# A change to a kernel

A Trainium2 kernel in Tile for eight cores. Each change is traced through the code before it is run; then its result is given, and at the end why.

## The inputs

From the reference program:

~~~python
kernel_name = 'mk_cond_seq_d2_seqx_r4_d69f15'
~~~

The reference program's inputs, by name, type and shape, before any split over the cores:

~~~text
x: bfloat16 [16, 256, 256]
cond_1024: bfloat16 [16, 256]
condB_cfgscale: bfloat16 [16]
L0_cond_norm_in_w: bfloat16 [256]
L0_cond_pre_w: bfloat16 [256, 256]
L0_cond_harm_w: bfloat16 [256, 16]
L0_cond_harm_b: bfloat16 [256]
L0_cond_style_w: bfloat16 [256, 256]
L0_cond_merge_w: bfloat16 [256, 512]
L0_cond_merge_b: bfloat16 [256]
L0_cond_ffn_w1: bfloat16 [1024, 256]
L0_cond_ffn_b1: bfloat16 [1024]
L0_cond_ffn_w2: bfloat16 [256, 1024]
L0_cond_ffn_b2: bfloat16 [256]
L0_cond_norm_out_w: bfloat16 [256]
L1_cond_W_ada: bfloat16 [256, 256]
L1_cond_b_ada: bfloat16 [256]
L1_cond_ln1_g: bfloat16 [256]
L1_cond_ln1_b: bfloat16 [256]
L1_cond_Wqkv: bfloat16 [3072, 256]
L1_cond_qn_g: bfloat16 [64]
L1_cond_qn_b: bfloat16 [64]
L1_cond_kn_g: bfloat16 [64]
L1_cond_kn_b: bfloat16 [64]
L1_cond_Wout: bfloat16 [256, 1024]
L1_cond_mlp_g: bfloat16 [256]
L1_cond_mlp_b: bfloat16 [256]
L1_cond_Wgate: bfloat16 [8, 256]
L1_cond_fc1s: bfloat16 [8, 1024, 256]
L1_cond_b1s: bfloat16 [8, 1024]
L1_cond_fc2s: bfloat16 [8, 256, 1024]
L1_cond_b2s: bfloat16 [8, 256]
~~~

## The kernel

This version passes the check below.

~~~python
import numpy as np
import ml_dtypes
import concourse.bass as bass
from concourse import mybir
from concourse.libnrt import ArmIdentity, get_fabric
F32 = mybir.dt.float32
F16 = mybir.dt.float16
BF = mybir.dt.bfloat16
AF = mybir.ActivationFunctionType
OP = mybir.AluOpType
AX = mybir.AxisListType
ENG = mybir.EngineType
GROUPS = [list(range(8))]
CORES = ("core_a", "core_b", "hbm")
NPASS = 6
CAP = 96
NPC = 2
LAG = 12
def input_shard_spec():
    return {
        "x": (CORES, None, None),
        "cond_1024": (CORES, None),
        "condB_cfgscale": (CORES,),
        "L1_cond_fc1s": (CORES, None, None),
        "L1_cond_fc2s": (CORES, None, None),
    }
def _bf(a):
    return np.ascontiguousarray(a).astype(ml_dtypes.bfloat16)
def _consts():
    p = np.arange(128)
    ident = np.eye(128, dtype=np.float32)
    cent = np.eye(128, dtype=np.float32) - (p[:, None] // 64 == p[None, :] // 64) / 64.0
    T = 256
    fold = np.zeros((T, T), np.float32)
    for t in range(T):
        for w in range(4):
            fold[min(t + w, T - 1), t] += 0.25
    fold = fold.reshape(2, 128, T).transpose(1, 0, 2).reshape(128, 2 * T)
    ones = np.ones((128, 128), np.float32)
    tri = (p[:, None] <= p[None, :]).astype(np.float32)
    sel = np.zeros((128, 16, 32), np.float32)
    selT = np.zeros((32, 16, 128), np.float32)
    for t in range(16):
        for h in range(2):
            sel[h * 64 : h * 64 + 64, t, 2 * t + h] = 1 / 64.0
            selT[2 * t + h, t, h * 64 : h * 64 + 64] = 1.0
    pos = (np.arange(T) / max(1, T - 1)).astype(np.float32)
    kf = np.arange(1, 9, dtype=np.float32)
    ang = (2.0 * np.pi * pos[:, None] * kf[None, :]).astype(np.float32)
    hst = np.stack([np.sin(ang), np.cos(ang)], -1).reshape(T, 16).astype(np.float32)
    hh = np.zeros((128, T), np.float32)
    hh[:16] = hst.T
    cb1 = np.concatenate([ident, fold, ones, hh], 1)
    iob = np.broadcast_to(np.arange(1, 129, dtype=np.float32), (128, 128))
    cb2 = np.concatenate([cent, tri, sel.reshape(128, -1), iob], 1)
    r = (p % 16).astype(np.float64)
    thr0 = (r / 16)[:, None]
    cps = np.stack([-r * 16.0 ** -(k + 1) - 16.0 ** -(k + 1) + (r * 16.0 ** -(k + 2) if k < NPASS - 1 else 0) for k in range(NPASS)], 1)
    steps = np.broadcast_to(16.0 ** -(np.arange(NPASS) + 1.0), (128, NPASS))
    cf = np.concatenate([ident, thr0, cps, steps], 1).astype(np.float32)
    maskr = ((p % 16)[:, None] == np.arange(16)[None, :]).astype(np.float16)
    return _bf(cb1), _bf(cb2), _bf(selT.reshape(32, -1)), np.ascontiguousarray(cf), np.ascontiguousarray(maskr)
def kernel(tc, ins, outs):
    nc = tc.nc
    out = outs[0]
    PE, ACT, DVE, POOL, SP = nc.tensor, nc.scalar, nc.vector, nc.gpsimd, nc.sync
    cb1_np, cb2_np, st_np, cf_np, mr_np = _consts()
    cb1_d = nc.inline_tensor(cb1_np, name="cb1")
    cb2_d = nc.inline_tensor(cb2_np, name="cb2")
    st_d = nc.inline_tensor(st_np, name="selt")
    cf_d = nc.inline_tensor(cf_np, name="cf")
    mr_d = nc.inline_tensor(mr_np, name="maskr")
    with tc.sbuf_pool(name="keep", bufs=1) as kp:
        def K(shape, dt, name):
            return kp.tile(shape, dt, name=name)
        CB1 = K([128, cb1_np.shape[1]], BF, "CB1")
        CB2 = K([128, cb2_np.shape[1]], BF, "CB2")
        CF = K([128, cf_np.shape[1]], F32, "CF")
        MR = K([128, 16], F16, "MR")
        b2all = K([8, 256], BF, "b2all")
        EXPO = K([128, 3], F32, "EXPO")
        E6, E5, ONE = EXPO[:, 0:1], EXPO[:, 1:2], EXPO[:, 2:3]
        ONEH = K([128, 128], F16, "ONEH")
        VB = K([128, 24], F32, "VB")
        B1S = K([128, 64], F32, "B1S")
        tok = K([128, 4, 264], F32, "tok")
        gm = K([128, 4, 8], F32, "gm")
        GR = K([128, 512], F32, "GR")
        WALL = K([128, 8, 4096], BF, "WALL")
        tokn = K([128, 4, 256], BF, "tokn")
        IDB, ONES, HST = CB1[:, 0:128], CB1[:, 640:768], CB1[0:16, 768:1024]
        FOLD = CB1[:, 128:640].rearrange("p (k t) -> p k t", k=2)
        CENT, TRI = CB2[:, 0:128], CB2[:, 128:256]
        SEL = CB2[:, 256:768].rearrange("p (t m) -> p t m", t=16)
        IOTAB = CB2[:, 768 : 768 + CAP]
        IDF, THR0, CPS, STEP = CF[:, 0:128], CF[:, 128:129], CF[:, 129 : 129 + NPASS], CF[:, 129 + NPASS : 129 + 2 * NPASS]
        B1, B2, BADA, LG, LB, MG, MLB = VB[:, 0:8], VB[:, 8:10], VB[:, 10:12], VB[:, 12:14], VB[:, 14:16], VB[:, 16:18], VB[:, 18:20]
        QG, QB, KG = VB[:, 20:21], VB[:, 21:22], VB[:, 22:23]
        fpool = tc.sbuf_pool(name="fr", bufs=1)
        fp = fpool.__enter__()
        fwork = tc.sbuf_pool(name="fw", bufs=2)
        wk = [fwork.__enter__()]
        front = tc.psum_pool(name="ps", bufs=1)
        ps = front.__enter__()
        share = {
            "w1_n": "a", "aT0": "a", "q0": "a", "aT1": "b", "q1": "b", "La0": "c", "k0": "c", "La1": "d", "k1": "d",
            "Lb0": "e", "vS0": "e", "Lb1": "f", "vS1": "f", "wq_n": "g", "oS0": "g", "wk_n": "h", "oS1": "h", "w1T": "i", "oT0": "i",
            "w2T": "j", "oT1": "j", "wv_n": "k", "woT": "k", "f1_n": "l", "wqT": "l", "f2_n": "m", "wkT": "m", "w2_n": "n", "wvT": "n",
            "pre_n": "o", "hn0": "o", "sty_n": "p", "hn1": "p", "gate": "q", "x11": "q",
        }
        def T(shape, dt, name):
            return fp.tile(shape, dt, name=name, tag=share.get(name, name))
        def W(shape, dt, tag, bufs=None):
            return wk[0].tile(shape, dt, name=tag, tag=tag, bufs=bufs)
        def A(shape=(128, 512), dt=F32):
            return ps.tile(list(shape), dt, name="A", tag="A", bufs=7)
        vpa = T([10, 128], BF, "vpa")
        vpb = T([23, 128], BF, "vpb")
        vpc = T([64, 128], BF, "vpc")
        cfgb = T([128, 2], BF, "cfgb")
        wrow = [T([2, 256], BF, f"wrow{b}") for b in range(2)]
        sE = [T([2, 256], BF, f"sE{b}") for b in range(2)]
        b2row = T([1, 264], BF, "b2row")
        harm = T([128, 2, 16], BF, "harm")
        wg_n = T([8, 256], BF, "wg_n")
        SELTt = T([32, 2048], BF, "SELT")
        SELT = SELTt[:].rearrange("p (t m) -> p t m", t=16)
        xt = T([128, 4, 256], BF, "xt")
        def vec(eng, tile_, row, key, n):
            eng.dma_start(out=tile_[row : row + n, :], in_=ins[key][:].rearrange("(c p) -> c p", p=128))
        def row(eng, dst, key):
            eng.dma_start(out=dst, in_=ins[key][:].rearrange("(o d) -> o d", o=1))
        def load_w(eng, name, key, ot, inn, pat="(t p) i -> p t i"):
            t = T([128, ot, inn], BF, name)
            eng.dma_start(out=t[:], in_=ins[key].rearrange(pat, p=128))
            return t
        SP.dma_start(out=xt[:], in_=ins["x"][:, :, :].rearrange("b (j p) d -> p (b j) d", p=128))
        ACT.dma_start(out=CB1[:], in_=cb1_d[:, :])
        ACT.dma_start(out=harm[:], in_=ins["L0_cond_harm_w"].rearrange("(t p) i -> p t i", p=128))
        SP.dma_start(out=vpa[0:4, :], in_=ins["cond_1024"][:, :].rearrange("b (c p) -> (b c) p", p=128))
        vec(ACT, vpa, 4, "L0_cond_norm_in_w", 2)
        vec(SP, vpa, 6, "L0_cond_harm_b", 2)
        pre_n = load_w(SP, "pre_n", "L0_cond_pre_w", 2, 256)
        sty_n = load_w(SP, "sty_n", "L0_cond_style_w", 2, 256)
        vec(POOL, vpa, 8, "L0_cond_norm_out_w", 2)
        POOL.dma_start(out=cfgb[:], in_=ins["condB_cfgscale"][:].partition_broadcast(128))
        for b in range(2):
            row(POOL, wrow[b][1:2, :], "L0_cond_merge_b")
        vec(POOL, vpb, 0, "L0_cond_ffn_b1", 8)
        vec(POOL, vpb, 8, "L0_cond_ffn_b2", 2)
        row(POOL, b2row[0:1, 0:256], "L0_cond_ffn_b2")
        vec(POOL, vpb, 10, "L1_cond_b_ada", 2)
        vec(POOL, vpb, 12, "L1_cond_ln1_g", 2)
        vec(POOL, vpb, 14, "L1_cond_ln1_b", 2)
        vec(POOL, vpb, 16, "L1_cond_mlp_g", 2)
        vec(POOL, vpb, 18, "L1_cond_mlp_b", 2)
        for i, k in enumerate(("qn_g", "qn_b", "kn_g")):
            for h in range(2):
                row(POOL, vpb[20 + i : 21 + i, h * 64 : h * 64 + 64], "L1_cond_" + k)
        mrg_n = load_w(SP, "mrg_n", "L0_cond_merge_w", 2, 512)
        SP.dma_start(out=wg_n[:], in_=ins["L1_cond_Wgate"][:, :])
        w1_n = load_w(SP, "w1_n", "L0_cond_ffn_w1", 8, 256)
        w2_n = load_w(SP, "w2_n", "L0_cond_ffn_w2", 2, 1024)
        ada_n = load_w(SP, "ada_n", "L1_cond_W_ada", 2, 256)
        SP.dma_start(out=CB2[:], in_=cb2_d[:, :])
        qkv_n = []
        for i, nm in enumerate(("wq_n", "wk_n", "wv_n")):
            t_ = T([128, 8, 256], BF, nm)
            SP.dma_start(out=t_[:], in_=ins["L1_cond_Wqkv"][i * 1024 : (i + 1) * 1024, :].rearrange("(t p) i -> p t i", p=128))
            qkv_n.append(t_)
        SP.dma_start(out=SELTt[:], in_=st_d[:, :])
        out_n = load_w(SP, "out_n", "L1_cond_Wout", 2, 1024)
        SP.dma_start(out=vpc[:], in_=ins["L1_cond_b1s"].rearrange("e (c p) -> (e c) p", p=128))
        SP.dma_start(out=b2all[:], in_=ins["L1_cond_b2s"][:, :])
        SP.dma_start(out=CF[:], in_=cf_d[:, :])
        SP.dma_start(out=MR[:], in_=mr_d[:, :])
        f1_n = load_w(SP, "f1_n", "L1_cond_fc1s", 8, 256, "e (t p) i -> p (e t) i")
        f2_n = load_w(SP, "f2_n", "L1_cond_fc2s", 2, 1024, "e (t p) i -> p (e t) i")
        flip = [0]
        def evac(dst, src, eng=None, scale=None, bias=None):
            if eng is None:
                flip[0] ^= 1
                eng = "v" if flip[0] else "s"
            if eng == "v":
                if scale is None and bias is None:
                    DVE.tensor_copy(dst, src)
                elif bias is None:
                    DVE.tensor_scalar(dst, src, scale, None, OP.mult)
                elif scale is None:
                    DVE.tensor_scalar(dst, src, bias, None, OP.add)
                else:
                    DVE.tensor_scalar(dst, src, scale, bias, OP.mult, OP.add)
            else:
                if scale is None and bias is None:
                    ACT.copy(dst, src)
                else:
                    ACT.activation(dst, src, AF.Identity, bias=0.0 if bias is None else bias, scale=1.0 if scale is None else scale)
        def transpose_rows(dst, src, ot, kc, scale=None, rhs=None, t0=0):
            step = 8 if rhs is None else 4
            for c in range(kc):
                for g in range(0, ot, step):
                    n = min(step, ot - g)
                    pt = A([128, n, 128], BF if rhs is None else F32)
                    for i in range(n):
                        blk = src[:, t0 + g + i, c * 128 : (c + 1) * 128]
                        if rhs is None:
                            PE.transpose(pt[:, i, :], blk, IDB)
                        else:
                            PE.matmul(pt[:, i, :], lhsT=blk, rhs=rhs, start=True, stop=True)
                    evac(dst[:, c, g * 128 : (g + n) * 128], pt[:].rearrange("p n o -> p (n o)"), scale=None if scale is None else scale(c))
                    yield
        def transpose_cols(dst, src, kc):
            for g in range(0, kc, 4):
                n = min(4, kc - g)
                pt = A([128, n, 256], BF)
                for i in range(n):
                    for o in range(2):
                        PE.transpose(pt[:, i, o * 128 : (o + 1) * 128], src[:, o, (g + i) * 128 : (g + i + 1) * 128], IDB)
                evac(dst[:, g : g + n, 0:256], pt[:])
                yield
        def rsqrt(dst, src, eps_, op=OP.add, tmp=None):
            tmp = dst if tmp is None else tmp
            if op == OP.max:
                DVE.tensor_scalar(tmp, src, eps_, None, op)
                ACT.activation(tmp, tmp, AF.Ln)
            else:
                ACT.activation(tmp, src, AF.Ln, bias=(E6 if eps_ == 1e-6 else E5)[0 : tmp.shape[0], :])
            ACT.activation(dst, tmp, AF.Exp, scale=-0.5)
        TABLE = "natural_log_exp_and_others"
        ACT.preload_act_table_set(TABLE)
        POOL.memset(ONEH[:], 1.0)
        DVE.memset(EXPO[:, 0:1], 1e-6)
        DVE.memset(EXPO[:, 1:2], 1e-5)
        DVE.memset(EXPO[:, 2:3], 1.0)
        for b in range(2):
            DVE.memset(sE[b][:], 1.0)
        VA = T([128, 10], F32, "VA")
        COND, NIW, HB, NOW = VA[:, 0:4], VA[:, 4:6], VA[:, 6:8], VA[:, 8:10]
        gate = T([128, 2, 256], F32, "gate")
        preT = T([128, 2, 256], BF, "preT")
        styT = T([128, 2, 256], BF, "styT")
        mrgT = T([128, 4, 256], BF, "mrgT")
        w1T = T([128, 2, 1024], BF, "w1T")
        w2T = T([128, 8, 264], BF, "w2T")
        XR = T([128, 2, 264], BF, "XR")
        WGT = XR[:, :, 256:264]
        condT = T([128, 2, 2], BF, "condT")
        tg = T([128, 2, 2], F32, "tg")
        tgR = T([128, 2, 2, 128], BF, "tgR")
        cfgh = T([128, 2], F32, "cfgh")
        omc = T([128, 2], F32, "omc")
        sh = T([128, 2, 2], F32, "sh")
        wqT = T([128, 2, 1024], BF, "wqT")
        wkT = T([128, 2, 1024], BF, "wkT")
        wvT = T([128, 2, 1024], BF, "wvT")
        woT = T([128, 8, 264], BF, "woT")
        FS = T([128, 4096], BF, "FS")
        def prep_gate():
            pv = A([128, 10], BF)
            PE.transpose(pv[:], vpa[:], IDB[0:10, 0:10])
            DVE.tensor_copy(VA[:], pv[:])
            ph = A([16, 256], BF)
            for o in range(2):
                PE.transpose(ph[:, o * 128 : (o + 1) * 128], harm[:, o, :], IDB)
            hwT = T([16, 256], BF, "hwT")
            DVE.tensor_copy(hwT[:], ph[:])
            nhb = T([128, 2], F32, "nhb")
            DVE.tensor_scalar(nhb[:], HB, -1.0, None, OP.mult)
            pg = A([128, 2, 256], F32)
            for c in range(2):
                PE.matmul(pg[:, c, :], lhsT=hwT[:, c * 128 : (c + 1) * 128], rhs=HST, start=True, stop=True)
            for c in range(2):
                ACT.activation(gate[:, c, :], pg[:, c, :], AF.Exp, bias=nhb[:, c : c + 1], scale=-1.0)
            ACT.activation(gate[:], gate[:], AF.Ln, bias=ONE)
            ACT.activation(gate[:], gate[:], AF.Exp, scale=-1.0)
            yield
            yield from transpose_rows(preT, pre_n, 2, 2, scale=lambda c: NIW[:, c : c + 1])
        def prep_target():
            yield from transpose_rows(styT, sty_n, 2, 2)
            DVE.tensor_copy(condT[:].rearrange("p c b -> p b c"), COND.rearrange("p (b c) -> p b c", b=2))
            ptg = A([128, 2, 2], F32)
            for m in range(2):
                for c in range(2):
                    PE.matmul(ptg[:, m, :], lhsT=styT[:, c, m * 128 : (m + 1) * 128], rhs=condT[:, c, :], start=(c == 0), stop=(c == 1))
            DVE.tensor_copy(tg[:], ptg[:])
            tsqb = T([128, 2, 2], BF, "tsqb")
            DVE.tensor_tensor(tsqb[:], tg[:], tg[:], OP.mult)
            pts = A([128, 2], F32)
            for c in range(2):
                PE.matmul(pts[:], lhsT=ONES, rhs=tsqb[:, c, :], start=(c == 0), stop=(c == 1))
            rnt = T([128, 2], F32, "rnt")
            rsqrt(rnt[:], pts[:], 1e-24, OP.max, rnt[:])
            DVE.tensor_scalar(cfgh[:], cfgb[:], 2.0, -2.0, OP.min, OP.max)
            DVE.tensor_scalar(cfgh[:], cfgh[:], 0.5, None, OP.mult)
            DVE.tensor_scalar(omc[:], cfgh[:], -1.0, 1.0, OP.mult, OP.add)
            DVE.scalar_tensor_tensor(rnt[:], rnt[:], -1.0, cfgh[:], OP.mult, OP.mult)
            for b in range(2):
                tgs = W([128, 2], F32, "tgs")
                DVE.tensor_scalar(tgs[:], tg[:, :, b], rnt[:, b : b + 1], None, OP.mult)
                for c in range(2):
                    DVE.tensor_scalar(tgR[:, c, b, :], ONES, tgs[:, c : c + 1], None, OP.mult)
            yield
        def prep_merge():
            yield from transpose_cols(mrgT, mrg_n, 4)
            tgb = T([128, 2, 2], BF, "tgb")
            DVE.tensor_copy(tgb[:], tg[:])
            for b in range(2):
                pr = A([1, 256], F32)
                for c in range(2):
                    PE.matmul(pr[:], lhsT=tgb[:, c, b : b + 1], rhs=mrgT[:, 2 + c, :], start=(c == 0), stop=(c == 1))
                DVE.tensor_copy(wrow[b][0:1, :], pr[:])
            yield
        def prep_ffn():
            yield from transpose_rows(w1T, w1_n, 8, 2, scale=lambda c: NOW[:, c : c + 1])
            pvb = A([128, 23], BF)
            PE.transpose(pvb[:], vpb[:], IDB[0:23, 0:23])
            DVE.tensor_copy(VB[:, 0:23], pvb[:])
            POOL.memset(XR[:], 0.0)
            pw = A([128, 2, 8], BF)
            for c in range(2):
                PE.transpose(pw[:, c, :], wg_n[:, c * 128 : (c + 1) * 128], IDB[0:8, 0:8])
            for c in range(2):
                POOL.tensor_copy(XR[:, c, c * 128 : (c + 1) * 128], IDB)
            DVE.tensor_copy(XR[:, :, 256:264], pw[:])
            yield
        def prep_ffn2():
            yield from transpose_cols(w2T, w2_n, 8)
            pwg = A([128, 8, 8], F32)
            for k in range(8):
                for c in range(2):
                    PE.matmul(pwg[:, k, :], lhsT=w2_n[:, c, k * 128 : (k + 1) * 128], rhs=WGT[:, c, :], start=(c == 0), stop=(c == 1))
            DVE.tensor_copy(w2T[:, :, 256:264], pwg[:])
            b2c = T([128, 2], BF, "b2c")
            DVE.tensor_copy(b2c[:], B2)
            pb2 = A([1, 8], F32)
            for c in range(2):
                PE.matmul(pb2[:], lhsT=b2c[:, c : c + 1], rhs=WGT[:, c, :], start=(c == 0), stop=(c == 1))
            DVE.tensor_copy(b2row[0:1, 256:264], pb2[:])
            yield
        def prep_shift():
            sg = T([128, 2, 2], F32, "sg")
            ACT.activation(sg[:], condT[:], AF.Exp, scale=-1.0)
            DVE.tensor_scalar(sg[:], sg[:], 1.0, None, OP.add)
            DVE.reciprocal(sg[:], sg[:])
            sil = T([128, 2, 2], BF, "sil")
            DVE.tensor_tensor(sil[:], sg[:], condT[:], OP.mult)
            adaT = T([128, 2, 256], BF, "adaT")
            yield from transpose_rows(adaT, ada_n, 2, 2)
            psh = A([128, 2, 2], F32)
            for m in range(2):
                for c in range(2):
                    PE.matmul(psh[:, m, :], lhsT=adaT[:, c, m * 128 : (m + 1) * 128], rhs=sil[:, c, :], start=(c == 0), stop=(c == 1))
            lbb = T([128, 2], F32, "lbb")
            DVE.tensor_tensor(lbb[:], LB, BADA, OP.add)
            for m in range(2):
                DVE.tensor_scalar(sh[:, m, :], psh[:, m, :], lbb[:, m : m + 1], None, OP.add)
            yield
        def prep_qkv():
            yield from transpose_rows(wqT, qkv_n[0], 8, 2, rhs=CENT)
            yield from transpose_rows(wkT, qkv_n[1], 8, 2, rhs=CENT)
            yield from transpose_rows(wvT, qkv_n[2], 8, 2)
        def prep_out():
            yield from transpose_cols(woT, out_n, 8)
            pwo = A([128, 8, 8], F32)
            for k in range(8):
                for c in range(2):
                    PE.matmul(pwo[:, k, :], lhsT=out_n[:, c, k * 128 : (k + 1) * 128], rhs=WGT[:, c, :], start=(c == 0), stop=(c == 1))
            DVE.tensor_copy(woT[:, :, 256:264], pwo[:])
            pvc = A([128, 64], BF)
            PE.transpose(pvc[:], vpc[:], IDB[0:64, 0:64])
            DVE.tensor_copy(B1S[:], pvc[:])
            yield
        def prep_expert():
            yield from transpose_rows(FS[:, 0:2048].rearrange("p (c h) -> p c h", c=2), f1_n, 8, 2)
            yield from transpose_cols(FS[:, 2048:4096].rearrange("p (k d) -> p k d", k=8), f2_n, 8)
            with tc.collective(replica_groups=GROUPS, shared_outs=[WALL[:]], sems=1) as cc:
                i0 = cc.remote_dma_broadcast_einops(WALL[:], FS[:], remote_sem=cc.sems[0], repeat="R p f -> S p R f")
                cc.wait_inc(cc.sems[0], i0, acquire=[WALL[:]])
            yield
        def chain(b):
            ssq, rx = (T([128, 2], F32, f"{n}{b}") for n in ("ssq", "rx"))
            La = T([128, 4, 2, 256], BF, f"La{b}")
            xn, fT, gT, gsq = (La[:, i] for i in range(4))
            for j in range(2):
                jk = W([128, 256], BF, "jk")
                ACT.activation(jk[:], xt[:, 2 * b + j, :], AF.Square, scale=1.0 / 16, accum_out=ssq[:, j : j + 1])
            rsqrt(rx[:], ssq[:], 1e-6)
            for j in range(2):
                DVE.tensor_scalar(xn[:, j, :], xt[:, 2 * b + j, :], rx[:, j : j + 1], None, OP.mult)
            xT = T([128, 2, 256], BF, f"xT{b}")
            px = A([128, 2, 256], BF)
            for c in range(2):
                for j in range(2):
                    PE.transpose(px[:, c, j * 128 : (j + 1) * 128], xt[:, 2 * b + j, c * 128 : (c + 1) * 128], IDB)
            evac(xT[:], px[:], "v")
            yield 1
            pf = A([128, 2, 256])
            for c in range(2):
                for k in range(2):
                    PE.matmul(pf[:, c, :], lhsT=xn[:, k, c * 128 : (c + 1) * 128], rhs=FOLD[:, k, :], start=(k == 0), stop=(k == 1))
            evac(fT, pf[:], "s")
            yield 1
            if b == 0:
                yield from prep_gate()
            pz = A([128, 2, 256])
            for m in range(2):
                for c in range(2):
                    PE.matmul(pz[:, m, :], lhsT=preT[:, c, m * 128 : (m + 1) * 128], rhs=fT[:, c, :], start=(c == 0), stop=(c == 1))
            DVE.tensor_tensor(gT, pz[:], gate[:], OP.mult)
            DVE.tensor_tensor(gsq, gT, gT, OP.mult)
            yield 1
            if b == 0:
                yield from prep_target()
            pd = A([128, 2, 256])
            for c in range(2):
                PE.matmul(pd[:, 0, :], lhsT=tgR[:, c, b, :], rhs=gT[:, c, :], start=(c == 0), stop=(c == 1))
            for c in range(2):
                PE.matmul(pd[:, 1, :], lhsT=ONES, rhs=gsq[:, c, :], start=(c == 0), stop=(c == 1))
            rg = W([128, 256], F32, "rg")
            rsqrt(rg[:], pd[:, 1, :], 1e-24, OP.max, rg[:])
            sc = W([128, 256], F32, "sc")
            DVE.tensor_tensor(sc[:], pd[:, 0, :], rg[:], OP.mult)
            oms = W([128, 256], BF, "oms")
            DVE.tensor_scalar(oms[:], sc[:], omc[:, b : b + 1], None, OP.add)
            DVE.tensor_scalar(sE[b][0:1, :], sc[0:1, :], -1.0, cfgh[0:1, b : b + 1], OP.mult, OP.add)
            Lb = T([128, 4, 2, 256], BF, f"Lb{b}")
            u, y, ysq, hT0 = (Lb[:, i] for i in range(4))
            DVE.tensor_tensor(u, gT, oms[:].rearrange("p (o t) -> p o t", o=1).broadcast_to([128, 2, 256]), OP.mult)
            yield 1
            if b == 0:
                yield from prep_merge()
            py = A([128, 2, 256])
            for m in range(2):
                for c in range(4):
                    PE.matmul(py[:, m, :], lhsT=mrgT[:, c, m * 128 : (m + 1) * 128], rhs=xT[:, c, :] if c < 2 else u[:, c - 2, :], start=(c == 0), stop=False)
                PE.matmul(py[:, m, :], lhsT=wrow[b][:, m * 128 : (m + 1) * 128], rhs=sE[b][:], start=False, stop=True)
            DVE.tensor_copy(y, py[:])
            ACT.activation(ysq, py[:], AF.Square, scale=1.0 / 16)
            pys = A([128, 256])
            for m in range(2):
                PE.matmul(pys[:], lhsT=ONES, rhs=ysq[:, m, :], start=(m == 0), stop=(m == 1))
            ry = W([128, 256], BF, "ry")
            ryf = W([128, 256], F32, "rg")
            rsqrt(ry[:], pys[:], 1e-6, tmp=ryf[:])
            DVE.tensor_tensor(hT0, y, ry[:].rearrange("p (o t) -> p o t", o=1).broadcast_to([128, 2, 256]), OP.mult)
            yield 1
            if b == 0:
                yield from prep_ffn()
            aT = T([128, 8, 256], BF, f"aT{b}")
            for mp in range(4):
                pa = A([128, 2, 256])
                for i in range(2):
                    m = mp * 2 + i
                    for c in range(2):
                        PE.matmul(pa[:, i, :], lhsT=w1T[:, c, m * 128 : (m + 1) * 128], rhs=hT0[:, c, :], start=(c == 0), stop=(c == 1))
                for i in range(2):
                    m = mp * 2 + i
                    ACT.activation(aT[:, m, :], pa[:, i, :], AF.Gelu, bias=B1[:, m : m + 1])
                if b == 1 and mp == 3:
                    ACT.preload_act_table_set(TABLE)
                yield 1
            if b == 0:
                yield from prep_expert()
                yield from prep_ffn2()
                yield from prep_shift()
            x1 = T([128, 2, 264], F32, f"x1{b}")
            st = T([128, 2, 6], F32, f"st{b}")
            mv = T([128, 2, 2], F32, f"mv{b}")
            r1 = T([128, 2], F32, f"r1{b}")
            hn = T([128, 2, 256], BF, f"hn{b}")
            for n in range(2):
                pn = A([128, 264], F32)
                for k in range(8):
                    PE.matmul(pn[:], lhsT=aT[:, k, n * 128 : (n + 1) * 128], rhs=w2T[:, k, :], start=(k == 0), stop=False)
                PE.matmul(pn[:], lhsT=ONES[0:1, :], rhs=b2row[:], start=False, stop=False)
                for c in range(2):
                    PE.matmul(pn[:], lhsT=xT[:, c, n * 128 : (n + 1) * 128], rhs=XR[:, c, :], start=False, stop=(c == 1))
                evac(x1[:, n, :], pn[:], "s")
                DVE.bn_stats(st[:, n, :], x1[:, n, 0:256])
                DVE.bn_aggr(mv[:, n, :], st[:, n, :])
                yield 1
            rsqrt(r1[:], mv[:, :, 1], 1e-5)
            for n in range(2):
                DVE.tensor_scalar(hn[:, n, :], x1[:, n, 0:256], mv[:, n, 0:1], r1[:, n : n + 1], OP.subtract, OP.mult)
            hT = T([128, 2, 256], BF, f"hT{b}")
            phn = A([128, 2, 256], BF)
            for c in range(2):
                for n in range(2):
                    PE.transpose(phn[:, c, n * 128 : (n + 1) * 128], hn[:, n, c * 128 : (c + 1) * 128], IDB)
            for c in range(2):
                evac(hT[:, c, :], phn[:, c, :], "v", scale=LG[:, c : c + 1], bias=sh[:, c, b : b + 1])
            yield 1
            if b == 0:
                yield from prep_qkv()
            qh = T([128, 8, 256], BF, f"q{b}")
            kh = T([128, 8, 256], BF, f"k{b}")
            def qk(tp):
                return (qh if tp < 4 else kh)[:, 2 * (tp % 4) : 2 * (tp % 4) + 2, :]
            pvar = ps.tile([32, 256], F32, name="V", tag="V", bufs=1)
            sqs = []
            def variance(tp):
                for i in range(2):
                    PE.matmul(pvar[:], lhsT=SEL[:, 2 * tp + i, :], rhs=sqs[tp][:, i, :], start=(tp == 0 and i == 0), stop=(tp == 7 and i == 1))
            for tp in range(8):
                wt = wqT if tp < 4 else wkT
                pq = A([128, 2, 256])
                for i in range(2):
                    m = (tp % 4) * 2 + i
                    for c in range(2):
                        PE.matmul(pq[:, i, :], lhsT=wt[:, c, m * 128 : (m + 1) * 128], rhs=hT[:, c, :], start=(c == 0), stop=(c == 1))
                evac(qk(tp), pq[:], "s")
                sq = W([128, 2, 256], BF, "sq", 3)
                DVE.tensor_tensor(sq[:], qk(tp), qk(tp), OP.mult)
                sqs.append(sq)
                if tp:
                    variance(tp - 1)
                yield 1
            variance(7)
            rB = T([32, 256], BF, f"rB{b}")
            rBf = W([32, 256], F32, "rBf", 1)
            rsqrt(rB[:], pvar[:], 1e-5, tmp=rBf[:])
            vS = T([128, 2, 16, 66], BF, f"vS{b}")
            POOL.memset(vS[:, :, :, 64:66], 1.0)
            for n in range(2):
                for hf in range(2):
                    pvv = A([128, 8, 64], F32)
                    for c in range(2):
                        PE.matmul(pvv[:].rearrange("p h d -> p (h d)"), lhsT=hT[:, c, n * 128 : (n + 1) * 128], rhs=wvT[:, c, hf * 512 : (hf + 1) * 512], start=(c == 0), stop=(c == 1))
                    evac(vS[:, n, hf * 8 : (hf + 1) * 8, 0:64], pvv[:])
                    yield 1
            oS = T([128, 2, 1024], BF, f"oS{b}")
            def scale_pair(tp):
                pb = A([128, 2, 256])
                for i in range(2):
                    PE.matmul(pb[:, i, :], lhsT=SELT[:, 2 * tp + i, :], rhs=rB[:], start=True, stop=True)
                v_ = qk(tp)
                DVE.scalar_tensor_tensor(v_, pb[:], QG if tp < 4 else KG, v_, OP.mult, OP.mult)
                if tp < 4:
                    DVE.tensor_scalar(v_, v_, QB, None, OP.add)
            Ps = {}
            def attend(t):
                s = [A([128, 2, 256]) for _ in range(2)]
                for mt in range(2):
                    for hh in range(2):
                        PE.matmul(
                            s[hh][:, mt, :],
                            lhsT=kh[hh * 64 : hh * 64 + 64, t, mt * 128 : (mt + 1) * 128],
                            rhs=qh[hh * 64 : hh * 64 + 64, t, :],
                            start=True, stop=True,
                        )
                P = W([128, 2, 2, 256], BF, "P", 3)
                for hh in range(2):
                    ACT.activation(P[:, hh], s[hh][:], AF.Exp, scale=0.125)
                Ps[t] = P
            def weigh(t):
                P = Ps[t]
                po = A([128, 2, 2, 66], F32)
                for nt in range(2):
                    for hh in range(2):
                        for mt in range(2):
                            PE.matmul(
                                po[:, nt, hh, :],
                                lhsT=P[:, hh, mt, nt * 128 : (nt + 1) * 128],
                                rhs=vS[:, mt, 2 * t + hh, :],
                                start=(mt == 0), stop=(mt == 1),
                            )
                rz = W([128, 2, 2, 1], F32, "rz", 3)
                DVE.reciprocal(rz[:], po[:, :, :, 64:65])
                for nt in range(2):
                    DVE.tensor_tensor(
                        oS[:, nt, t * 128 : (t + 1) * 128].rearrange("p (h d) -> p h d", h=2),
                        po[:, nt, :, 0:64], rz[:, nt, :, :].broadcast_to([128, 2, 64]), OP.mult)
            scale_pair(0)
            scale_pair(4)
            yield 1
            for t in range(8):
                attend(t)
                if t % 2 == 0 and t < 6:
                    scale_pair(t // 2 + 1)
                    scale_pair(t // 2 + 5)
                yield 1
                if t:
                    weigh(t - 1)
                    yield 1
            weigh(7)
            yield 1
            if b == 0:
                yield from prep_out()
            oT = T([128, 8, 256], BF, f"oT{b}")
            for t in range(0, 8, 4):
                pt = A([128, 4, 256], BF)
                for i in range(4):
                    for n in range(2):
                        PE.transpose(pt[:, i, n * 128 : (n + 1) * 128], oS[:, n, (t + i) * 128 : (t + i + 1) * 128], IDB)
                evac(oT[:, t : t + 4, :], pt[:])
                yield 1
            for n in range(2):
                pw_ = A([128, 264], F32)
                for t in range(8):
                    PE.matmul(pw_[:], lhsT=oT[:, t, n * 128 : (n + 1) * 128], rhs=woT[:, t, :], start=(t == 0), stop=(t == 7))
                DVE.tensor_tensor(tok[:, 2 * b + n, :], pw_[:], x1[:, n, :], OP.add)
                yield 1
            B = slice(2 * b, 2 * b + 2)
            L = tok[:, B, 256:264]
            mx = T([128, 2, 1], F32, f"mx{b}")
            DVE.tensor_reduce(mx[:], L, AX.X, OP.max)
            ge = T([128, 2, 8], F32, f"ge{b}")
            DVE.tensor_tensor(ge[:], L, mx[:].broadcast_to([128, 2, 8]), OP.subtract)
            ACT.activation(ge[:], ge[:], AF.Exp)
            gs = T([128, 2, 1], F32, f"gs{b}")
            DVE.tensor_reduce(gs[:], ge[:], AX.X, OP.add)
            DVE.reciprocal(gs[:], gs[:])
            DVE.tensor_tensor(gm[:, B, :], ge[:], gs[:].broadcast_to([128, 2, 8]), OP.mult)
            grep = T([128, 2, 8, 16], F32, f"grep{b}")
            pgr = A([128, 2, 128], F32)
            for n in range(2):
                DVE.tensor_copy(grep[:, n], gm[:, 2 * b + n, :].rearrange("p (e o) -> p e o", o=1).broadcast_to([128, 8, 16]))
                PE.transpose(pgr[:, n, :], grep[:, n].rearrange("p e r -> p (e r)"), IDF)
            DVE.tensor_copy(GR[:, b * 256 : (b + 1) * 256], pgr[:].rearrange("p n t -> p (n t)"))
            for n in range(2):
                DVE.bn_stats(st[:, n, :], tok[:, 2 * b + n, 0:256])
                DVE.bn_aggr(mv[:, n, :], st[:, n, :])
            rsqrt(r1[:], mv[:, :, 1], 1e-5)
            for n in range(2):
                DVE.tensor_scalar(tokn[:, 2 * b + n, :], tok[:, 2 * b + n, 0:256], mv[:, n, 0:1], r1[:, n : n + 1], OP.subtract, OP.mult)
            yield 1
        order = tc.manual_schedule(engines={ENG.PE, ENG.Activation, ENG.DVE})
        order.__enter__()
        c0, c1 = chain(0), chain(1)
        ahead = behind = 0
        live0 = live1 = True
        while live0 or live1:
            if live0:
                u = next(c0, "end")
                live0 = u != "end"
                ahead += u == 1
            if (ahead >= (1 if behind < 9 else LAG) or not live0) and live1:
                live1 = next(c1, "end") != "end"
                ahead -= 1
                behind += 1
        order.__exit__(None, None, None)
        front.__exit__(None, None, None)
        fwork.__exit__(None, None, None)
        fpool.__exit__(None, None, None)
        with (
            tc.sbuf_pool(name="bk", bufs=1, reuse_waits="tile") as bp,
            tc.sbuf_pool(name="bw", bufs=2, reuse_waits="tile") as bw,
            tc.psum_pool(name="pt", bufs=1, reuse_waits="tile") as pq2,
        ):
            wk[0] = bw
            def Q(shape, dt=F32):
                return pq2.tile(list(shape), dt, name="Q", tag="Q", bufs=3)
            def T(shape, dt, name):
                return bp.tile(shape, dt, name=name)
            V16 = T([128, 512], F32, "V16")
            THR = T([128, 8], F32, "THR")
            every = T([128, 8, 4, 256], BF, "every")
            wal = [WALL[:, e] for e in range(8)]
            with tc.collective(replica_groups=GROUPS, shared_outs=[V16[:], THR[:], every[:]], sems=2 + NPC) as cc:
                i0 = cc.remote_dma_broadcast_einops(V16[:], GR[:], remote_sem=cc.sems[0], rearrange="R (S c) f -> S (R c) f", sizes={"c": 16})
                cc.wait_inc(cc.sems[0], i0, acquire=[V16[:]])
                base = T([128, NPASS + 1], F32, "base")
                part = T([128, NPASS + 1], F32, "part")
                thr = T([128, 1], F32, "thr")
                DVE.tensor_copy(base[:, 0:1], THR0)
                DVE.memset(part[:, 0:1], 0.0)
                for k in range(NPASS):
                    jk = W([128, 512], BF, "jv")
                    cnt = W([128, 1], F32, "cnt")
                    DVE.scalar_tensor_tensor(jk[:], V16[:], part[:, k : k + 1], base[:, k : k + 1].broadcast_to([128, 512]), OP.subtract, OP.is_ge, accum_out=cnt[:])
                    cm = W([128, 16], F16, "cm")
                    DVE.tensor_scalar(cm[:], MR[:], cnt[:], None, OP.mult)
                    pc = Q([128, 16])
                    PE.matmul(pc[:], lhsT=ONEH[:], rhs=cm[:], start=True, stop=True)
                    jn = W([128, 16], F32, "jn")
                    DVE.scalar_tensor_tensor(base[:, k + 1 : k + 2], base[:, k : k + 1], part[:, k : k + 1], CPS[:, k : k + 1], OP.add, OP.add)
                    DVE.scalar_tensor_tensor(jn[:], pc[:], 512.0, STEP[:, k : k + 1].broadcast_to([128, 16]), OP.is_ge, OP.mult, accum_out=part[:, k + 1 : k + 2])
                DVE.tensor_tensor(thr[:], base[:, NPASS : NPASS + 1], part[:, NPASS : NPASS + 1], OP.add)
                i1 = cc.remote_dma_broadcast_einops(THR[:], thr[:], remote_sem=cc.sems[1], repeat="R p f -> S p (R f)")
                cc.wait_inc(cc.sems[1], i1, acquire=[THR[:]])
                mskf = T([128, 4, 8], F32, "mskf")
                mskb = T([128, 4, 8], BF, "mskb")
                thb = THR[:].rearrange("p (o e) -> p o e", o=1).broadcast_to([128, 4, 8])
                DVE.tensor_tensor(mskb[:], gm[:], thb, OP.is_ge)
                DVE.tensor_tensor(mskf[:], gm[:], thb, OP.is_ge)
                ppos = Q([128, 4, 8])
                PE.matmul(ppos[:], lhsT=TRI, rhs=mskb[:], start=True, stop=False)
                for n in range(1, 4):
                    PE.matmul(ppos[:, n:4], lhsT=ONES, rhs=mskb[:, 0 : 4 - n], start=False, stop=(n == 3))
                pos = T([128, 4, 8], F32, "pos")
                DVE.tensor_tensor(pos[:], ppos[:], mskf[:], OP.mult)
                gmm = T([128, 4, 8], BF, "gmm")
                POOL.tensor_tensor(gmm[:], gm[:], mskf[:], OP.mult)
                acc = [pq2.tile([128, 2, 256], F32, name=f"acc{i}", tag=f"acc{i}", bufs=1) for i in range(2)]
                xsT, hg, STs = {}, {}, {}
                def stage_a(e):
                    S = W([128, 4, CAP], BF, "S1", 2)
                    Sw = W([128, 4, CAP], BF, "Sw", 2)
                    for n in range(4):
                        DVE.tensor_scalar(S[:, n, :], IOTAB, pos[:, n, e : e + 1], None, OP.is_equal)
                    for n in range(4):
                        DVE.tensor_scalar(Sw[:, n, :], IOTAB, pos[:, n, e : e + 1], gm[:, n, e : e + 1], OP.is_equal, OP.mult)
                    px_ = Q([128, 2, CAP])
                    for c in range(2):
                        for n in range(4):
                            PE.matmul(px_[:, c, :], lhsT=tokn[:, n, c * 128 : (c + 1) * 128], rhs=S[:, n, :], start=(n == 0), stop=(n == 3))
                    xs = W([128, 2, CAP], BF, "xs", 2)
                    for c in range(2):
                        DVE.tensor_scalar(xs[:, c, :], px_[:, c, :], MG[:, c : c + 1], MLB[:, c : c + 1], OP.mult, OP.add)
                    xsT[e] = xs
                    pst = Q([CAP, 4, 128], BF)
                    for n in range(4):
                        PE.transpose(pst[:, n, :], Sw[:, n, :], IDB)
                    ST = W([CAP, 512], BF, "ST", 3)
                    ACT.copy(ST[:], pst[:].rearrange("p n t -> p (n t)"))
                    STs[e] = ST
                def stage_b(e):
                    g = W([128, 8, CAP], BF, "hg", 2)
                    for hf in range(2):
                        ph_ = pq2.tile([128, 4, CAP], F32, name="H", tag="H", bufs=3)
                        for i in range(4):
                            m = hf * 4 + i
                            for c in range(2):
                                PE.matmul(ph_[:, i, :], lhsT=wal[e][:, c * 1024 + m * 128 : c * 1024 + (m + 1) * 128], rhs=xsT[e][:, c, :], start=(c == 0), stop=(c == 1))
                        hb = W([128, 4, CAP], F32, "hb", 2)
                        DVE.tensor_tensor(hb[:], ph_[:], B1S[:, e * 8 + hf * 4 : e * 8 + hf * 4 + 4].rearrange("p (m o) -> p m o", o=1).broadcast_to([128, 4, CAP]), OP.add)
                        ACT.activation(g[:, hf * 4 : hf * 4 + 4, :], hb[:], AF.Gelu_apprx_tanh)
                    hg[e] = g
                def stage_c(e):
                    py_ = Q([CAP, 256])
                    for k in range(8):
                        PE.matmul(py_[:], lhsT=hg[e][:, k, :], rhs=wal[e][:, 2048 + k * 256 : 2048 + (k + 1) * 256], start=(k == 0), stop=(k == 7))
                    Y = W([CAP, 256], BF, "Y", 2)
                    evac(Y[:], py_[:], "v" if e % 2 else "s")
                    for n in range(4):
                        PE.matmul(acc[n // 2][:, n % 2, :], lhsT=STs[e][:, n * 128 : (n + 1) * 128], rhs=Y[:], start=False, stop=(e == 7 and n % 2 == 1))
                stage_a(0)
                stage_a(1)
                pgm = Q([8, 4, 128], BF)
                for n in range(4):
                    PE.transpose(pgm[:, n, :], gmm[:, n, :], IDB)
                gmT = T([8, 4, 128], BF, "gmT")
                ACT.copy(gmT[:], pgm[:])
                for n in range(4):
                    PE.matmul(acc[n // 2][:, n % 2, :], lhsT=gmT[:, n, :], rhs=b2all[:], start=(n % 2 == 0), stop=False)
                for e in range(8):
                    stage_b(e)
                    if e + 2 < 8:
                        stage_a(e + 2)
                    stage_c(e)
                FO = T([128, 4, 256], BF, "FO")
                for n in range(4):
                    DVE.tensor_tensor(FO[:, n, :], acc[n // 2][:, n % 2, :], tok[:, n, 0:256], OP.add)
                per = 4 // NPC
                ov = out[:, :, :].flatten_outer_dims().rearrange("(r j p) d -> p r j d", r=8, p=128)
                place = {}
                for q in range(512):
                    a_ = ArmIdentity(q, n=512)
                    place[(a_.node_id_4, a_.logical)] = a_.pa
                fab = get_fabric()
                for arm in tc.SwitchCoreId([ENG.Pool, ENG.SP, ENG.Activation]):
                    me = arm.logical % 8
                    root = place[(arm.node_id_4, arm.logical - me)]
                    mask = fab.get_dma_mask(arm.pa.rid, int(arm.pa.se_id), root.rid, int(root.se_id))
                    if me:
                        for q in range(NPC):
                            cc.remote_dma(every[:, me, q * per : (q + 1) * per, :], FO[:, q * per : (q + 1) * per, :], remote_sem=cc.sems[2 + q], pid=root.pnc, routing_id=root.rid, dma_engine_mask=mask)
                    else:
                        total = 0
                        for r in range(1, 8):
                            o = place[(arm.node_id_4, arm.logical + r)]
                            total += fab.get_dma_mask(o.rid, int(o.se_id), root.rid, int(root.se_id)).bit_count()
                        SP.dma_start(out=ov[:, 0], in_=FO[:])
                        for q in range(NPC):
                            cc.wait_inc(cc.sems[2 + q], total, acquire=[every[:, :, q * per : (q + 1) * per, :]])
                            for h, eng in ((0, SP), (1, ACT)):
                                lo, hi = (1, 4) if h == 0 else (4, 8)
                                for j in range(q * per, (q + 1) * per):
                                    eng.dma_start(out=ov[:, lo:hi, j], in_=every[:, lo:hi, j])
~~~

## The check

Each version is built for the chip and then run in the instruction-level simulator with its race detector on. The run must end, and the outputs must be finite and agree with the reference within bounds. A version can fail by a data race, a semaphore race, a deadlock, NaN or inf, wrong values, a read of memory that it has not written, or a refusal by the build. The simulator fills memory that was never written with NaN and refuses most reads of bytes that still belong to an earlier tile. Tile gives a tile its slot at its first write; tiles of one tag take their slots in the order in which the code first writes them, while other ready work may be reordered; a deadlock over slots is found when the kernel is built.

## Change 1, to the kernel above

~~~diff
--- before.py
+++ after.py
@@ -16,6 +16,7 @@
 CAP = 96
 NPC = 2
 LAG = 12
+RATE = 1
 def input_shard_spec():
     return {
         "x": (CORES, None, None),
@@ -95,7 +96,7 @@
         IOTAB = CB2[:, 768 : 768 + CAP]
         IDF, THR0, CPS, STEP = CF[:, 0:128], CF[:, 128:129], CF[:, 129 : 129 + NPASS], CF[:, 129 + NPASS : 129 + 2 * NPASS]
         B1, B2, BADA, LG, LB, MG, MLB = VB[:, 0:8], VB[:, 8:10], VB[:, 10:12], VB[:, 12:14], VB[:, 14:16], VB[:, 16:18], VB[:, 18:20]
-        QG, QB, KG = VB[:, 20:21], VB[:, 21:22], VB[:, 22:23]
+        QB = VB[:, 20:21]
         fpool = tc.sbuf_pool(name="fr", bufs=1)
         fp = fpool.__enter__()
         fwork = tc.sbuf_pool(name="fw", bufs=2)
@@ -104,8 +105,8 @@
         ps = front.__enter__()
         share = {
             "w1_n": "a", "aT0": "a", "q0": "a", "aT1": "b", "q1": "b", "La0": "c", "k0": "c", "La1": "d", "k1": "d",
-            "Lb0": "e", "vS0": "e", "Lb1": "f", "vS1": "f", "wq_n": "g", "oS0": "g", "wk_n": "h", "oS1": "h", "w1T": "i", "oT0": "i",
-            "w2T": "j", "oT1": "j", "wv_n": "k", "woT": "k", "f1_n": "l", "wqT": "l", "f2_n": "m", "wkT": "m", "w2_n": "n", "wvT": "n",
+            "Lb0": "e", "vS0": "e", "Lb1": "f", "vS1": "f", "wq_n": "g", "oS0": "g", "wk_n": "h", "oS1": "h", "w1T": "i", "w2T": "j", "f1_n": "l", "oT0": "l", "f2_n": "m", "oT1": "m",
+            "wv_n": "k", "woT": "k", "w2_n": "n", "wvT": "n",
             "pre_n": "o", "hn0": "o", "sty_n": "p", "hn1": "p", "gate": "q", "x11": "q",
         }
         def T(shape, dt, name):
@@ -115,7 +116,7 @@
         def A(shape=(128, 512), dt=F32):
             return ps.tile(list(shape), dt, name="A", tag="A", bufs=7)
         vpa = T([10, 128], BF, "vpa")
-        vpb = T([23, 128], BF, "vpb")
+        vpb = T([21, 128], BF, "vpb")
         vpc = T([64, 128], BF, "vpc")
         cfgb = T([128, 2], BF, "cfgb")
         wrow = [T([2, 256], BF, f"wrow{b}") for b in range(2)]
@@ -124,6 +125,7 @@
         harm = T([128, 2, 16], BF, "harm")
         wg_n = T([8, 256], BF, "wg_n")
         SELTt = T([32, 2048], BF, "SELT")
+        gains = T([32, 2, 64], BF, "gains")
         SELT = SELTt[:].rearrange("p (t m) -> p t m", t=16)
         xt = T([128, 4, 256], BF, "xt")
         def vec(eng, tile_, row, key, n):
@@ -154,9 +156,11 @@
         vec(POOL, vpb, 14, "L1_cond_ln1_b", 2)
         vec(POOL, vpb, 16, "L1_cond_mlp_g", 2)
         vec(POOL, vpb, 18, "L1_cond_mlp_b", 2)
-        for i, k in enumerate(("qn_g", "qn_b", "kn_g")):
+        for i, k in enumerate(("qn_b",)):
             for h in range(2):
                 row(POOL, vpb[20 + i : 21 + i, h * 64 : h * 64 + 64], "L1_cond_" + k)
+        for i, k in enumerate(("qn_g", "kn_g")):
+            POOL.dma_start(out=gains[:, i, :], in_=ins["L1_cond_" + k][:].partition_broadcast(32))
         mrg_n = load_w(SP, "mrg_n", "L0_cond_merge_w", 2, 512)
         SP.dma_start(out=wg_n[:], in_=ins["L1_cond_Wgate"][:, :])
         w1_n = load_w(SP, "w1_n", "L0_cond_ffn_w1", 8, 256)
@@ -300,8 +304,7 @@
                 for c in range(2):
                     DVE.tensor_scalar(tgR[:, c, b, :], ONES, tgs[:, c : c + 1], None, OP.mult)
             yield
-        def prep_merge():
-            yield from transpose_cols(mrgT, mrg_n, 4)
+        def prep_row():
             tgb = T([128, 2, 2], BF, "tgb")
             DVE.tensor_copy(tgb[:], tg[:])
             for b in range(2):
@@ -311,10 +314,9 @@
                 DVE.tensor_copy(wrow[b][0:1, :], pr[:])
             yield
         def prep_ffn():
-            yield from transpose_rows(w1T, w1_n, 8, 2, scale=lambda c: NOW[:, c : c + 1])
-            pvb = A([128, 23], BF)
-            PE.transpose(pvb[:], vpb[:], IDB[0:23, 0:23])
-            DVE.tensor_copy(VB[:, 0:23], pvb[:])
+            pvb = A([128, 21], BF)
+            PE.transpose(pvb[:], vpb[:], IDB[0:21, 0:21])
+            DVE.tensor_copy(VB[:, 0:21], pvb[:])
             POOL.memset(XR[:], 0.0)
             pw = A([128, 2, 8], BF)
             for c in range(2):
@@ -359,6 +361,11 @@
             yield from transpose_rows(wqT, qkv_n[0], 8, 2, rhs=CENT)
             yield from transpose_rows(wkT, qkv_n[1], 8, 2, rhs=CENT)
             yield from transpose_rows(wvT, qkv_n[2], 8, 2)
+        def prep_gains():
+            for i in range(2):
+                v_ = SELTt[:, i * 1024 : (i + 1) * 1024].rearrange("p (a d) -> p a d", d=64)
+                DVE.tensor_tensor(v_, v_, gains[:, i : i + 1, :].broadcast_to([32, 16, 64]), OP.mult)
+            yield
         def prep_out():
             yield from transpose_cols(woT, out_n, 8)
             pwo = A([128, 8, 8], F32)
@@ -377,6 +384,30 @@
                 i0 = cc.remote_dma_broadcast_einops(WALL[:], FS[:], remote_sem=cc.sems[0], repeat="R p f -> S p R f")
                 cc.wait_inc(cc.sems[0], i0, acquire=[WALL[:]])
             yield
+        def background():
+            yield from transpose_cols(mrgT, mrg_n, 4)
+            yield "merge"
+            yield from transpose_rows(w1T, w1_n, 8, 2, scale=lambda c: NOW[:, c : c + 1])
+            yield from prep_ffn()
+            yield "ffn"
+            yield from prep_ffn2()
+            yield from prep_shift()
+            yield "ffn2"
+            yield from prep_qkv()
+            yield from prep_gains()
+            yield "qkv"
+            yield from prep_out()
+            yield "out"
+            yield from prep_expert()
+            yield "expert"
+        bg = background()
+        done = set()
+        def fill(n):
+            for _ in range(n):
+                done.add(next(bg, "end"))
+        def need(name):
+            while name not in done:
+                fill(1)
         def chain(b):
             ssq, rx = (T([128, 2], F32, f"{n}{b}") for n in ("ssq", "rx"))
             La = T([128, 4, 2, 256], BF, f"La{b}")
@@ -428,7 +459,8 @@
             DVE.tensor_tensor(u, gT, oms[:].rearrange("p (o t) -> p o t", o=1).broadcast_to([128, 2, 256]), OP.mult)
             yield 1
             if b == 0:
-                yield from prep_merge()
+                need("merge")
+                yield from prep_row()
             py = A([128, 2, 256])
             for m in range(2):
                 for c in range(4):
@@ -444,8 +476,7 @@
             rsqrt(ry[:], pys[:], 1e-6, tmp=ryf[:])
             DVE.tensor_tensor(hT0, y, ry[:].rearrange("p (o t) -> p o t", o=1).broadcast_to([128, 2, 256]), OP.mult)
             yield 1
-            if b == 0:
-                yield from prep_ffn()
+            need("ffn")
             aT = T([128, 8, 256], BF, f"aT{b}")
             for mp in range(4):
                 pa = A([128, 2, 256])
@@ -459,10 +490,7 @@
                 if b == 1 and mp == 3:
                     ACT.preload_act_table_set(TABLE)
                 yield 1
-            if b == 0:
-                yield from prep_expert()
-                yield from prep_ffn2()
-                yield from prep_shift()
+            need("ffn2")
             x1 = T([128, 2, 264], F32, f"x1{b}")
             st = T([128, 2, 6], F32, f"st{b}")
             mv = T([128, 2, 2], F32, f"mv{b}")
@@ -490,8 +518,7 @@
             for c in range(2):
                 evac(hT[:, c, :], phn[:, c, :], "v", scale=LG[:, c : c + 1], bias=sh[:, c, b : b + 1])
             yield 1
-            if b == 0:
-                yield from prep_qkv()
+            need("qkv")
             qh = T([128, 8, 256], BF, f"q{b}")
             kh = T([128, 8, 256], BF, f"k{b}")
             def qk(tp):
@@ -534,7 +561,7 @@
                 for i in range(2):
                     PE.matmul(pb[:, i, :], lhsT=SELT[:, 2 * tp + i, :], rhs=rB[:], start=True, stop=True)
                 v_ = qk(tp)
-                DVE.scalar_tensor_tensor(v_, pb[:], QG if tp < 4 else KG, v_, OP.mult, OP.mult)
+                DVE.tensor_tensor(v_, pb[:], v_, OP.mult)
                 if tp < 4:
                     DVE.tensor_scalar(v_, v_, QB, None, OP.add)
             Ps = {}
@@ -584,8 +611,7 @@
                     yield 1
             weigh(7)
             yield 1
-            if b == 0:
-                yield from prep_out()
+            need("out")
             oT = T([128, 8, 256], BF, f"oT{b}")
             for t in range(0, 8, 4):
                 pt = A([128, 4, 256], BF)
@@ -634,10 +660,13 @@
                 u = next(c0, "end")
                 live0 = u != "end"
                 ahead += u == 1
+                fill(RATE)
             if (ahead >= (1 if behind < 9 else LAG) or not live0) and live1:
                 live1 = next(c1, "end") != "end"
                 ahead -= 1
                 behind += 1
+                fill(RATE)
+        need("expert")
         order.__exit__(None, None, None)
         front.__exit__(None, None, None)
         fwork.__exit__(None, None, None)
~~~

### Trace

1. The diff, hunk by hunk.
 - `RATE = 1` is new.
 - `QG, QB, KG` become `QB = VB[:, 20:21]`.
 - `share`: w1T and w2T keep tags i and j alone; oT0 moves to l after f1_n, oT1 to m after f2_n; wqT and wkT get their own slots.
 - `vpb` shrinks to 21 rows.
 - `gains` [32,2,64] is new, with two POOL broadcast loads; the qn_g/kn_g rows leave `vpb`.
 - `prep_merge` becomes `prep_row`, without the mrgT transposes; `prep_ffn` loses the w1T transposes and uses 21 rows.
 - `prep_gains` multiplies SELT in place.
 - `background()`, `fill` and `need` are new.
 - `chain` uses `need(...)` in place of the inline preps; `scale_pair` drops its gain scalar.
 - The driver loop calls `fill(RATE)` after each chain step, and `need("expert")` at the end.

2. Gains arithmetic. SELT is [32, 16, 128]. Columns 0..1023 hold t=0..7, which `scale_pair` uses for tp 0..3 (q); columns 1024..2047 serve k. Row 2t+h is 1 on columns h*64..h*64+63, so viewing 1024 columns as 16 by 64 and multiplying by the 64 gains places gain[d] on each head. A product of 1 or 0 with a bf16 gain is exact. Then `v_ * pb`, followed by `+ QB`, is the old formula. In `tensor_tensor(v_, pb, v_)` only `pb` lies in PSUM, which the Trainium skill's PSUM page permits (at most one PSUM tensor input). Sound.

3. `vpb` at 21 rows: the fills are 0..7, 8..9, 10..19, and row 20 for qn_b in two halves. `IDB[0:21, 0:21]` and `VB[:, 0:21]` agree, and nothing reads columns 21 or 22 now. Closed.

4. Space, in bytes per partition. Keep pool: 79584. Lettered tags: ten of 4096, e/f/j/k at 4224 each, o and p at 1024, q at 2112, total 62016. Other front tiles, with wqT and wkT (8192), FS 8192, SELT 4096, out_n 4096, gains 256 and the rest, come to about 52016. Work pool: about 17568. The sum is near 211200, against about 208 KiB. It is tight but below the limit by this count.

5. PSUM: tag A keeps 7 banks, V one; no new PSUM tag. Each background trip evacuates its A tile before yielding. No new bank is needed.

6. Is each background read preceded by its write? Previously the w1T transposes ran inside chain 0 at `prep_ffn`, well after `prep_gate`. Now their position depends on `fill`. The `manual_schedule` covers PE, Activation and DVE, so the traced position matters. The yields are walked by hand.
 - Iteration 1: `next(c0)` runs to the first `yield 1` (after `evac(xT[:], px[:], "v")`); ahead=1. Fill 1 runs `transpose_cols(mrgT, mrg_n, 4)`: range(0,4,4) has one trip. As ahead >= 1 and behind=0 < 9, c1 steps once; ahead=0, behind=1. Fill 2 returns "merge".
 - Iteration 2: `next(c0)` runs `pf` and `evac(fT, pf[:], "s")`, then stops at the second `yield 1`. Fill 3 enters `transpose_rows(w1T, w1_n, 8, 2, scale=lambda c: NOW[:, c : c + 1])` with c=0: eight transposes into one A tile, then `evac(..., scale=NOW[:, 0:1])`.

7. Who writes NOW by then? `NOW` is `VA[:, 8:10]`. The only writer of VA is `DVE.tensor_copy(VA[:], pv[:])` in `prep_gate`. Chain 0 reaches `yield from prep_gate()` only when resumed after its second yield, that is in iteration 3. Chain 1 skips it. So fill 3 issues the evacuation before any write to VA is traced. Whichever engine `flip` picks, both `DVE.tensor_scalar(dst, src, scale, ...)` and `ACT.activation(..., scale=scale)` read the [128,1] operand.

8. Could the dependency tracker place the VA write first? A read traced before the write becomes a predecessor of that write, not a successor. No `need` protects it either: `need("merge")` and the others make chains wait for the background, and nothing makes the background wait for chain 0. VA is its own tile with no shared tag and no earlier content. Fill 4, still in iteration 2 after c1, reads `NOW[:, 1:2]` in the same unwritten state. The suspicion leads to a failure on every schedule.

9. Remaining background reads, continuing the walk. Iterations 3, 4 and 5 of chain 0 are `prep_gate` yields (None), so ahead stays 0 and only fills 5, 6 and 7 occur: `prep_ffn`, "ffn", first w2T trip. Iteration 6 gives a `yield 1`, with fills 8 and 9: second w2T trip and the pwg block. Iteration 7 runs the first styT trip, then fill 10 enters `prep_shift`, whose `ACT.activation(sg[:], condT[:], AF.Exp, scale=-1.0)` reads condT. `prep_target` writes condT only after both styT trips, in iteration 9. That is a second unwritten read, later than the first.

10. Tags l and m: oT0 waits for f1_n's readers in `prep_expert`, but `need("out")` stops short of "expert". Were oT0 traced first, the in-order engines could wait on themselves. By iteration 7 the background is already in `prep_shift`, though, with `prep_qkv` having 4+4+2 trips and fifteen other units left, while chain 0 has some forty yields ahead before oT0, its eight-trip qk loop and some fifteen attend/weigh yields among them, each filling one unit. The expert transposes come before oT0. This closes by count.

11. Other tag turns: w1_n to aT0 follows `need("ffn")`; w2_n to wvT follows ffn2 in background order; wv_n to woT follows qkv; oS0/oS1 follow `need("qkv")`. All their readers precede. Fine.

12. Weighing: the gains, tags and space hold on this count. The first fault met is the w1T evacuation reading `VA[:, 8:9]` two iterations into the driver loop, before `prep_gate` copies into VA; it does not depend on timing. The condT read is the same kind and later. NaN filling would follow from such a read, but the read itself is the first offence. The forecast is a read of memory that was never written.

Verdict before the run: it reads memory that it has not written, or goes out of bounds (chance of passing: 4 in 100).

### Result

The version read memory that it had not written, or went out of bounds.

~~~text
concourse.bass_interp.WorkerFailure: Worker process crashed during simulation: 1 (exit code 1), 2 (exit code 1), 3 (exit code 1), 4 (exit code 1), 5 (exit code 1), 6 (exit code 1), 7 (exit code 1), 8 (exit code 1)
Worker 1 raised RuntimeError: Attempt to read data for sbuf tensor VA_194 (id: 46) accessed memory that's uninitialized
(The other workers' errors are in this exception's `raised`, and on stderr.)
~~~

## Trying a fix

Step 7 found it: VA_194 in worker 1's RuntimeError is the tile behind `NOW`, which the background's w1T scaling reads before `prep_gate` writes it. Step 9's condT read is the same slip. Holding loop fills until `behind` exceeds 3 puts both producers first.

~~~diff
--- before.py
+++ after.py
@@ -661,10 +661,10 @@
                 live0 = u != "end"
                 ahead += u == 1
-                fill(RATE)
+                fill(RATE if behind > 3 else 0)
             if (ahead >= (1 if behind < 9 else LAG) or not live0) and live1:
                 live1 = next(c1, "end") != "end"
                 ahead -= 1
                 behind += 1
-                fill(RATE)
+                fill(RATE if behind > 3 else 0)
         need("expert")
         order.__exit__(None, None, None)
~~~

When `behind` reaches 4, chain 0 has traced `prep_gate` and `prep_target`, so VA and condT are written; its first `need` also follows them. The later start threatens only the f1_n and f2_n slots. After `need("qkv")` at most 10 of 35 background units remain, while chain 0 yields 29 times before oT0, so the expert reads come first. No space is added. The background's Exp may now fall among the Gelus, a small risk. Chance of passing: 86 in 100.

The patched version passed the check.

The run confirms that with the loop fills held back the version passes; it tested the two guarded calls only together, and the patched version was not run on a chip. The patch cures the fault. It also holds back the mrgT trip, which reads neither `VA` nor `condT`, giving up that early interleaving with the chains. A wait placed in `background` just after `yield "merge"` could keep it. By the traced order the background's `AF.Exp` in `prep_shift` does fall among the Gelus, after trip `mp == 1` of both chains, and the version passed with it there.

## Why change 1 failed

The deciding rule is the code's trace order plus the checker's ban on unwritten reads: a read traced before the write cannot depend on it. `need` makes chains wait for the background; nothing made the background wait for chain 0. In the starting kernel `prep_ffn` ran inside chain 0 after `prep_gate`, which protected the same lines.

A chip would be harmed: w1T would be scaled by whatever bytes lay there (not run).

The trace in hindsight. The forecast was right. Steps 6 and 7 decided it, and they hold. Step 9's second fault, the early `condT` read, is in the failing code but not shown by the run, which stopped at `VA`; the patched version does not have it, since a loop fill now waits until chain 0 has passed `prep_target`. Reaching the simulator settles step 4's space doubt, and the build's slot check did not object to step 10's tag turns, in the failing version or with the fills started later.

To carry over. When inline preparation moves into a generator advanced by a step counter, list every tile it reads and count fills to confirm the writer is traced first. A one-way `need` does not guard what the background reads from the chain.
